# A change to a kernel

A Trainium2 kernel in raw Bass. Each change is traced through the code before it is run; then its result is given, and at the end why.

## The inputs

From the reference program:

~~~python
kernel_name = 'mk_recurrent_d1_jaxref_r4_818ee7'
_drawn_inputs = setup_inputs
def setup_inputs(seed: int=0):
    np.random.seed(seed)
    _w = jnp.asarray
    def _L0_attn_setup():
        import jax, jax.numpy as jnp
        import numpy as np
        THETA_BASE = 10000.0
        def _rope_tables(head_dim, seq_len):
            inv_freq = 1.0 / THETA_BASE ** (jnp.arange(0, head_dim, 2, dtype=jnp.float32) / head_dim)
            pos = jnp.arange(seq_len, dtype=jnp.float32)
            angles = pos[:, None] * inv_freq[None, :]
            angles = jnp.concatenate([angles, angles], axis=1)
            return (jnp.cos(angles), jnp.sin(angles))
        def _apply_rope(x, cos, sin):
            hd = x.shape[-1]
            x1, x2 = (x[..., :hd // 2], x[..., hd // 2:])
            rotated = jnp.concatenate([-x2, x1], axis=-1)
            return x * cos + rotated * sin
        key = jax.random.key(seed)
        ks = jax.random.split(key, 5)
        b, s, d = (2, 512, 256)
        x = jax.random.normal(ks[0], (b, s, d), dtype=jnp.float32)
        scale = 1.0 / np.sqrt(d)
        W_q = jax.random.normal(ks[1], (d, d), dtype=jnp.float32) * scale
        W_k = jax.random.normal(ks[2], (d, d), dtype=jnp.float32) * scale
        W_v = jax.random.normal(ks[3], (d, d), dtype=jnp.float32) * scale
        W_o = jax.random.normal(ks[4], (d, d), dtype=jnp.float32) * scale
        return {'x': x, 'W_q': W_q, 'W_k': W_k, 'W_v': W_v, 'W_o': W_o}
    _L0_attn_in = _L0_attn_setup()
    def _L0_ffn_setup():
        import jax, jax.numpy as jnp
        import numpy as np
        DIM = 256
        MLP_MULT = 4
        NUM_EXPERTS = 8
        EXPERT_HIDDEN = MLP_MULT * DIM // NUM_EXPERTS
        key = jax.random.key(seed)
        k_x, k_r, k_fc, k_pj = jax.random.split(key, 4)
        x = jax.random.normal(k_x, (4, 1024, DIM), dtype=jnp.float32)
        w_router = jax.random.normal(k_r, (NUM_EXPERTS, DIM), dtype=jnp.float32) * (1.0 / np.sqrt(DIM))
        w_fc = jax.random.normal(k_fc, (NUM_EXPERTS, EXPERT_HIDDEN, DIM), dtype=jnp.float32) * (1.0 / np.sqrt(DIM))
        w_proj = jax.random.normal(k_pj, (NUM_EXPERTS, DIM, EXPERT_HIDDEN), dtype=jnp.float32) * (1.0 / np.sqrt(EXPERT_HIDDEN))
        return {'x': x, 'w_router': w_router, 'w_fc': w_fc, 'w_proj': w_proj}
    _L0_ffn_in = _L0_ffn_setup()
    _d = {'L0_attn_x': _L0_attn_in['x'], 'L0_attn_W_q': _L0_attn_in['W_q'], 'L0_attn_W_k': _L0_attn_in['W_k'], 'L0_attn_W_v': _L0_attn_in['W_v'], 'L0_attn_W_o': _L0_attn_in['W_o'], 'L0_ffn_w_router': _L0_ffn_in['w_router'], 'L0_ffn_w_fc': _L0_ffn_in['w_fc'], 'L0_ffn_w_proj': _L0_ffn_in['w_proj']}
    _x0 = _d['L0_attn_x']
    _d['L0_attn_x'] = jax.random.normal(jax.random.fold_in(jax.random.key(seed), 1), (16, 1024, 256), dtype=_x0.dtype)
    del _x0
    return _d
def setup_inputs(seed=0):
    import zlib
    import numpy as np
    out = dict(_drawn_inputs(seed))
    spreads = {}
    factors = {}
    for name, (base, spread) in spreads.items():
        noise = np.random.default_rng([zlib.crc32(name.encode()), seed]).standard_normal(out[name].shape)
        drawn = base * np.exp(spread * noise) if base else spread * noise
        out[name] = jnp.asarray(drawn.astype(out[name].dtype))
    for name, factor in factors.items():
        out[name] = (out[name] * factor).astype(out[name].dtype)
    return out
~~~

## The kernel

This version passes the check below. Parts that the changes do not touch are left out, as marked.

~~~python
from contextlib import ExitStack
import numpy as np
import concourse.bass as bass
from concourse import mybir
F32 = mybir.dt.float32
BF16 = mybir.dt.bfloat16
F32R = mybir.dt.float32r
U32 = mybir.dt.uint32
ALU = mybir.AluOpType
ACT = mybir.ActivationFunctionType
P = 128
B, S, D = 16, 1024, 256
H, HD = 16, 16
E, HID = 8, 128
EPS = 1e-5
GH = 4
NG = H // GH
GW = GH * HD
TOK = 512
SUB = TOK // P
NT = B * S // TOK
TPB = S // TOK
DC = D // P
PARTS = 3
SLOT_Q = (0, 0, 0, 1, 1, 2)
SLOT_K = (0, 1, 2, 0, 1, 0)
KS = len(SLOT_Q) * HD
VW = 2 * HD
LOWEST = -3.0e38
NB = S // P
NS = NT * SUB
BLK = 256
NBLK = B * S // BLK + E
def routing_tables(nc, ctx):
    slot = ctx.enter_context(nc.sbuf_tensor("slot", [P, NS], U32))
    block_expert = ctx.enter_context(nc.sbuf_tensor("block_expert", [P, NBLK], U32))
    return slot, block_expert
def project_phase(nc, ctx, x, w_all, rope, expert_ids, parts_dram, v_dram, xn_dram, xs_dram,
                  tables):
    def sb(name, shape, dt=F32):
        return ctx.enter_context(nc.sbuf_tensor(name, shape, dt))
    def bank(name):
        return ctx.enter_context(nc.psum_tensor(name, [P, 512], F32))
    def sem(name):
        return ctx.enter_context(nc.semaphore(name))
    slot, block_expert = tables
    NQKV = w_all.shape[1]
    XR = 3
# ... lines 49 to 60 left out
    xn = sb("xn", [P, 2, SUB, D])
    xT_hl = [sb(f"xT_{n}", [P, 2, DC, TOK], F32R) for n in ("hi", "lo")]
    rope_c = sb("rope_c", [P, 2, 512])
    rope_s = sb("rope_s", [P, 2, 512])
    RR = 4
    roped = sb("roped", [P, RR, 512])
    rest = sb("rest", [P, RR, 512])
    v_sb = sb("v_sb", [P, 2, NG, SUB, GH * VW])
    parts = sb("parts", [P, 2, 4, PARTS, TOK], BF16)
    zeros = sb("zeros", [P, 4 * D])
    logits = sb("logits", [P, NS, E])
    ids_sb = sb("ids_sb", [P, E])
    ids_low = sb("ids_low", [P, E])
    best = sb("best", [P, NS])
    is_best = sb("is_best", [P, NS, E])
    first_best = sb("first_best", [P, NS])
    onehot = sb("onehot", [P, E, NS], BF16)
    earlier = sb("earlier", [P, P], BF16)
    ones_b = sb("ones_b", [P, P], BF16)
    lower_e = sb("lower_e", [P, E, E])
    sub_total = sb("sub_total", [P, E], BF16)
    before_sub = sb("before_sub", [P, E, NS], BF16)
    block_start = sb("block_start", [P, B * S // BLK])
    block_id = sb("block_id", [P, NBLK])
    exceeds = sb("exceeds", [P, E, B * S // BLK])
    n_blocks = sb("n_blocks", [P, E])
    lower_n = sb("lower_n", [P, E, E])
    first_block = sb("first_block", [P, E])
    end_block = sb("end_block", [P, E])
    first_row = sb("first_row", [P, E])
    past = sb("past", [P, NBLK, E])
    expert = sb("expert", [P, NBLK])
    row_of = sb("row_of", [P, E, NS])
    ps_f = [bank(f"ps_f{i}") for i in range(2)]
    ps_qk = [bank(f"ps_qk{i}") for i in range(2)]
    ps_vr = [bank(f"ps_vr{i}") for i in range(2)]
    ps_m = [bank(f"ps_m{i}") for i in range(2)]
    x_loaded = [sem(f"x_loaded{u}") for u in range(XR)]
    w_loaded = sem("w_loaded")
    tables_loaded = sem("tables_loaded")
    w_hi_cut = sem("w_hi_cut")
    w_lo_cut = sem("w_lo_cut")
    consts_zeroed = sem("consts_zeroed")
    consts_ready = sem("consts_ready")
    zeros_set = sem("zeros_set")
    xs_cleared = sem("xs_cleared")
    stats_done = sem("stats_done")
    var_ready = sem("var_ready")
    rstd_ready = sem("rstd_ready")
    shift_ready = sem("shift_ready")
    xn_ready = sem("xn_ready")
    f_ready = sem("f_ready")
    xT_hi_ready = sem("xT_hi_ready")
    xT_lo_ready = sem("xT_lo_ready")
    vr_ready = sem("vr_ready")
# ... lines 116 to 123 left out
    part2_done = sem("part2_done")
    part3_done = sem("part3_done")
    parts_stored = [sem(f"parts_stored{u}") for u in range(2)]
    v_stored = [sem(f"v_stored{u}") for u in range(2)]
    xn_stored = [sem(f"xn_stored{u}") for u in range(2)]
    route = sem("route")
    totals_ready = sem("totals_ready")
    counts_ready = sem("counts_ready")
    ranks_ready = sem("ranks_ready")
    CLEARS = NBLK * BLK // (4 * P)
    IDENT, ONES, CONSTS = 1, 2, 7
    LAG = 2
    block = ctx.enter_context(nc.Block())
    @block.sync
    def _(sp):
        def load_x(t):
            sp.dma_start(x_sb[:, t % XR], x[t].rearrange("(s p) d -> p s d", p=P)).then_inc(x_loaded[t % XR], 16)
        def store_xn(t):
            sp.dma_start(xn_dram[t], xn[:, t % 2].rearrange("p s d -> p (s d)")).then_inc(xn_stored[t % 2], 16)
        def clear_xs(i):
            sp.dma_start(xs_dram[i * 4 * P:(i + 1) * 4 * P].rearrange("(p a) d -> p (a d)", p=P),
                         zeros[:]).then_inc(xs_cleared, 16)
        load_x(0)
        sp.dma_start(w_all_raw[:], w_all.rearrange("(c p) n -> p c n", p=P)).then_inc(w_loaded, 16)
        load_x(1)
        sp.dma_start(rope_sb[:], rope.rearrange("(j p) a b c -> p j a b c", p=P)).then_inc(tables_loaded, 16)
        sp.dma_start(ids_sb[:], expert_ids).then_inc(tables_loaded, 16)
        load_x(2)
        sp.wait_ge(xn_ready, SUB)
        store_xn(0)
        load_x(3)
        sp.wait_ge(zeros_set, 1)
        for t in range(NT):
            u = t % 2
            if t + 1 < NT:
                sp.wait_ge(xn_ready, SUB * (t + 2))
                store_xn(t + 1)
                if t + 4 < NT:
                    load_x(t + 4)
            for i in range(CLEARS * t // NT, CLEARS * (t + 1) // NT):
                clear_xs(i)
            sp.wait_ge(v_ready, SUB * (t + 1))
            for g in range(NG):
                sp.dma_start(v_dram[t, g], v_sb[:, u, g]).then_inc(v_stored[u], 16)
            sp.wait_ge(part3_done, SUB * (t + 1))
            for blk in range(4):
                sp.dma_start(parts_dram[t, blk].rearrange("a r t -> r a t"),
                             parts[:, u, blk]).then_inc(parts_stored[u], 16)
        for u in range(2):
            sp.wait_ge(v_stored[u], 16 * NG * NT // 2)
            sp.wait_ge(parts_stored[u], 64 * NT // 2)
            sp.wait_ge(xn_stored[u], 16 * NT // 2)
        sp.wait_ge(xs_cleared, 16 * CLEARS)
    @block.gpsimd
    def _(pool):
        def rstd_of(t):
            u = t % 2
            pool.wait_ge(var_ready, 2 * (t + 1))
            if t >= 2:
                pool.wait_ge(xn_ready, SUB * (t - 1))
            nc.gpsimd.tensor_tensor(rstd[:, u], var_eps[:, u], minus_half[:], ALU.pow).then_inc(rstd_ready, 1)
            pool.wait_ge(rstd_ready, t + 1)
            nc.gpsimd.tensor_tensor(shift[:, u], minus_mean[:, u], rstd[:, u], ALU.mult).then_inc(shift_ready, 1)
        nc.gpsimd.memset(ident[:], 0.0).then_inc(consts_zeroed, 1)
        nc.gpsimd.memset(minus_half[:], -0.5).then_inc(consts_zeroed, 1)
        pool.wait_ge(consts_zeroed, 2)
        nc.gpsimd.affine_select(out=ident[:], in_=ident[:], compare_op=ALU.not_equal, fill=1.0, base=0,
                                pattern=[[-1, P]], channel_multiplier=1).then_inc(consts_ready, 1)
        rstd_of(0)
        rstd_of(1)
        nc.gpsimd.memset(zeros[:], 0.0).then_inc(zeros_set, 1)
        nc.gpsimd.memset(v_sb[:], 0.0).then_inc(consts_zeroed, 1)
        nc.gpsimd.memset(earlier[:], 1.0).then_inc(consts_zeroed, 1)
        nc.gpsimd.memset(lower_e[:], 1.0).then_inc(consts_zeroed, 1)
        pool.wait_ge(consts_zeroed, 5)
        ones = v_sb[:].rearrange("p u g s (h c) -> p (u g s h) c", h=GH)[:, :, HD:HD + 1]
        nc.gpsimd.memset(ones, 1.0).then_inc(consts_ready, 1)
        nc.gpsimd.memset(ones_b[:], 1.0).then_inc(consts_ready, 1)
        nc.gpsimd.affine_select(out=earlier[:], in_=earlier[:], compare_op=ALU.is_ge, fill=0.0, base=-1,
                                pattern=[[1, P]], channel_multiplier=-1).then_inc(consts_ready, 1)
        nc.gpsimd.affine_select(out=lower_e[:], in_=lower_e[:], compare_op=ALU.is_ge, fill=0.0, base=-1,
                                pattern=[[1, E], [-1, E]], channel_multiplier=0).then_inc(consts_ready, 1)
        nc.gpsimd.iota(block_start[:], pattern=[[BLK, B * S // BLK]], base=0, channel_multiplier=0,
                       allow_small_or_imprecise_dtypes=True).then_inc(consts_ready, 1)
        nc.gpsimd.iota(block_id[:], pattern=[[1, NBLK]], base=0, channel_multiplier=0,
                       allow_small_or_imprecise_dtypes=True).then_inc(consts_ready, 1)
        def part3(n):
            t, s = divmod(n, SUB)
            pool.wait_ge(part2_done, n + 1)
            nc.gpsimd.tensor_tensor(parts[:, t % 2, :, 2, s * P:(s + 1) * P],
                                    rest[:, n % RR].rearrange("p (b t) -> p b t", b=4),
                                    parts[:, t % 2, :, 1, s * P:(s + 1) * P],
                                    ALU.subtract).then_inc(part3_done, 1)
        for n in range(NS + LAG + 1):
            t, s = divmod(n, SUB)
            if n < NS:
                pool.wait_ge(qk_used, n + 1)
                if n >= RR:
                    pool.wait_ge(qkT_ready, n - RR + 1)
                nc.gpsimd.tensor_tensor(roped[:, n % RR, :], rope_c[:, n % 2, :], rope_s[:, n % 2, :],
                                        ALU.add).then_inc(roped_ready, 1)
                if s == SUB - 1 and t + 2 < NT:
                    rstd_of(t + 2)
            if n > LAG:
                part3(n - LAG - 1)
    @block.scalar
    def _(act):
        def apply(t, s):
            u = t % 2
            act.wait_ge(shift_ready, t + 1)
            if t >= 2:
                act.wait_ge(f_ready, SUB * (t - 1))
                act.wait_ge(xn_stored[u], 16 * (t // 2))
            nc.scalar.activation(xn[:, u, s, :], x_sb[:, t % XR, s, :], ACT.Identity,
                                 bias=shift[:, u, s:s + 1], scale=rstd[:, u, s:s + 1]).then_inc(xn_ready, 1)
        def xT_hi(t):
            act.wait_ge(f_ready, SUB * (t + 1))
            if t >= 2:
                act.wait_ge(qk_ready, SUB * (t - 1))
            for c in range(DC):
                nc.scalar.activation(xT_hl[0][:, t % 2, c, :], ps_f[c][:], ACT.Copy).then_inc(xT_hi_ready, 1)
        for s in range(SUB):
            apply(0, s)
        act.wait_ge(w_loaded, 16)
        nc.scalar.activation(w_all_hl[0][:], w_all_raw[:], ACT.Copy).then_inc(w_hi_cut, 1)
        xT_hi(0)
        act.wait_ge(consts_ready, ONES)
        def part1(n):
            t, s = divmod(n, SUB)
            act.wait_ge(qkT_ready, n + 1)
            if t >= 2:
                act.wait_ge(parts_stored[t % 2], 64 * (t // 2))
            nc.scalar.activation(parts[:, t % 2, :, 0, s * P:(s + 1) * P],
                                 ps_m[n % 2][:].rearrange("p (b t) -> p b t", b=4), ACT.Copy).then_inc(part1_done, 1)
        def part2(n):
            t, s = divmod(n, SUB)
            act.wait_ge(rest_ready, n + 1)
            nc.scalar.activation(parts[:, t % 2, :, 1, s * P:(s + 1) * P],
                                 rest[:, n % RR].rearrange("p (b t) -> p b t", b=4),
                                 ACT.Copy).then_inc(part2_done, 1)
        for n in range(NS + LAG + 1):
            t, s = divmod(n, SUB)
            if n < NS:
                if s == SUB - 1 and t + 1 < NT:
                    xT_hi(t + 1)
                act.wait_ge(vr_ready, n + 1)
                nc.scalar.activation(logits[:, n, :], ps_vr[n % 2][:, D:D + E], ACT.Copy).then_inc(logits_ready, 1)
                if t >= 2:
                    act.wait_ge(v_stored[t % 2], 16 * NG * (t // 2))
                nc.scalar.activation(
                    v_sb[:, t % 2, :, s, :].rearrange("p g (h c) -> p g h c", h=GH)[:, :, :, 0:HD],
                    ps_vr[n % 2][:, 0:D].rearrange("p (g h c) -> p g h c", g=NG, h=GH),
                    ACT.Copy).then_inc(v_ready, 1)
                if s < 2 and t + 1 < NT:
                    apply(t + 1, 2 * s)
                    apply(t + 1, 2 * s + 1)
            if LAG <= n < NS + LAG:
                part1(n - LAG)
            if n > LAG:
                part2(n - LAG - 1)
    @block.vector
    def _(dve):
        STATS = 2 * SUB
        def ln_stats(t, s):
            dve.wait_ge(x_loaded[t % XR], 16 * (t // XR + 1))
            if t >= 2 and s == 0:
                dve.wait_ge(shift_ready, t - 1)
            nc.vector.bn_stats(stats[:, t % 2, s, :], x_sb[:, t % XR, s, :]).then_inc(stats_done, 1)
        def ln_aggregate(t, s):
            dve.wait_ge(stats_done, STATS * t + SUB)
            nc.vector.bn_aggr(mv[:, t % 2, s, :], stats[:, t % 2, s, :]).then_inc(stats_done, 1)
        def ln_variance(t):
            dve.wait_ge(stats_done, STATS * (t + 1))
            nc.vector.tensor_scalar_add(var_eps[:, t % 2], mv[:, t % 2, :, 1], EPS).then_inc(var_ready, 1)
            nc.vector.tensor_scalar(minus_mean[:, t % 2], mv[:, t % 2, :, 0], -1.0, None,
                                    ALU.mult).then_inc(var_ready, 1)
# ... lines 300 to 316 left out
        def groups(ap):
            return ap.rearrange("p (a g c) -> p a g c", a=2, g=NG)
        def table(which, j, lo, hi):
            return rope_sb[:, j, which, :, lo:hi].unsqueeze(2).broadcast_to((P, 2, NG, hi - lo))
        HALF = GW // 2
# ... lines 322 to 354 left out
        dve.wait_ge(logits_ready, NS)
        nc.vector.tensor_reduce(best[:], logits[:], axis=mybir.AxisListType.X, op=ALU.max).then_inc(route, 1)
        nc.vector.tensor_scalar_add(ids_low[:], ids_sb[:], -float(E)).then_inc(route, 1)
        dve.wait_ge(route, 2)
# ... lines 359 to 369 left out
        ROUTED = 6
# ... lines 371 to 388 left out
        dve.wait_ge(route, ROUTED + 6)
        nc.vector.tensor_scalar(first_row[:], first_block[:], float(BLK), None, ALU.mult).then_inc(route, 1)
        nc.vector.tensor_tensor(end_block[:], first_block[:], n_blocks[:], ALU.add).then_inc(route, 1)
        dve.wait_ge(route, ROUTED + 8)
# ... lines 393 to 397 left out
        nc.vector.tensor_tensor(past[:], block_id[:].unsqueeze(2).broadcast_to((P, NBLK, E)),
                                end_block[:].unsqueeze(1).broadcast_to((P, NBLK, E)), ALU.is_ge).then_inc(route, 1)
        dve.wait_ge(route, ROUTED + 11)
        nc.vector.tensor_tensor(row_of[:], row_of[:], onehot[:], ALU.mult).then_inc(route, 1)
# ... lines 402 to 409 left out
    def _(pe):
        def transpose_xn(t, subs):
            for s in subs:
                pe.wait_ge(xn_ready, SUB * t + s + 1)
                if t > 0:
                    pe.wait_ge(xT_lo_ready, DC * t)
                for c in range(DC):
                    mm = nc.tensor.transpose(ps_f[c][:, s * P:(s + 1) * P], xn[:, t % 2, s, c * P:(c + 1) * P],
                                             ident[:])
                mm.then_inc(f_ready, 1)
        PASSES = [(c, i, j) for c in range(DC) for i, j in ((0, 0), (0, 1), (1, 0))]
        def three_passes(out, lhs, rhs):
            for c, i, j in PASSES:
                mm = nc.tensor.matmul(out, lhs(i, c), rhs(j, c), start=((c, i, j) == PASSES[0]),
                                      stop=((c, i, j) == PASSES[-1]))
            return mm
        def transpose_qk(n):
            pe.wait_ge(roped_ready, n + 1)
            if n >= 2:
                pe.wait_ge(rest_ready, n - 1)
            for blk in range(4):
                mm = nc.tensor.transpose(ps_m[n % 2][:, blk * P:(blk + 1) * P], roped[:, n % RR, blk * P:(blk + 1) * P],
                                         ident[:])
            mm.then_inc(qkT_ready, 1)
        pe.wait_ge(consts_ready, IDENT)
        transpose_xn(0, range(SUB))
        pe.wait_ge(w_lo_cut, 1)
        for n in range(NS + LAG):
            t, s = divmod(n, SUB)
            if n < NS:
                pe.wait_ge(xT_lo_ready, DC * (t + 1))
                def x_part(i, c):
                    return xT_hl[i][:, t % 2, c, s * P:(s + 1) * P]
                if n >= 2:
                    pe.wait_ge(v_ready, n - 1)
                three_passes(ps_vr[n % 2][:, 0:D + E], x_part,
                             lambda j, c: w_all_hl[j][:, c, 2 * D:NQKV]).then_inc(vr_ready, 1)
                if n >= 2:
                    pe.wait_ge(qk_used, n - 1)
                three_passes(ps_qk[n % 2][:], x_part, lambda j, c: w_all_hl[j][:, c, 0:2 * D]).then_inc(qk_ready, 1)
                if s in (1, 2) and t + 1 < NT:
                    transpose_xn(t + 1, (2 * s - 2, 2 * s - 1))
            if n >= LAG:
                transpose_qk(n - LAG)
        pe.wait_ge(route, 6)
        pe.wait_ge(consts_ready, CONSTS)
        for e in range(E):
            mm = nc.tensor.matmul(ps_f[0][:, 2 * e:2 * e + 2], onehot[:, e, :], ones_b[:, 0:2], start=True, stop=True)
        mm.then_inc(totals_ready, 1)
        pe.wait_ge(route, 7)
        nc.tensor.matmul(ps_f[1][:, 0:E], ones_b[:], sub_total[:], start=True, stop=True).then_inc(counts_ready, 1)
        pe.wait_ge(route, 8)
        pe.wait_ge(qk_used, NS)
        for j in range(2):
            nc.tensor.matmul(ps_qk[j][:], earlier[:], onehot[:, 4 * j:4 * j + 4, :].rearrange("p e s -> p (e s)"),
                             start=True, stop=False)
            nc.tensor.matmul(ps_qk[j][:], ones_b[:], before_sub[:, 4 * j:4 * j + 4, :].rearrange("p e s -> p (e s)"),
                             start=False, stop=True).then_inc(ranks_ready, 1)
def attention_phase(nc, ctx, parts_dram, v_dram, ctx_dram, xn_dram, xs_dram, token_row):
    def sb(name, shape, dt=F32):
        return ctx.enter_context(nc.sbuf_tensor(name, shape, dt))
    def bank(name, width=512):
        return ctx.enter_context(nc.psum_tensor(name, [P, width], F32))
    def sem(name):
        return ctx.enter_context(nc.semaphore(name))
    N = B * NG
    RING = NG
    KM = KS + PARTS
    HALVES = S // 512
    IB = 512 // P
# ... lines 480 to 487 left out
    max_parts = sb("max_parts", [P, HALVES, PARTS, GH * IB], BF16)
    max_rest = sb("max_rest", [P, HALVES, GH * IB])
    max_T = sb("max_T", [PARTS * GH * IB, HALVES, P], BF16)
    PB = 3
    probs = sb("probs", [P, PB, GH, 512])
    ctx_raw = sb("ctx_raw", [P, HALVES, 512])
    inv_sum = sb("inv_sum", [P, HALVES, IB * GH])
    ctx_out = sb("ctx_out", [P, HALVES, IB, GW])
    xn_sb = sb("xn_sb", [P, 2, SUB, D])
    RB = 4
    ps_rows = bank("ps_rows", RB * 512)
    CB = 3
    ps_cols = [bank(f"ps_cols{i}") for i in range(CB)]
    ps_ctx = bank("ps_ctx")
    a_consts = sem("a_consts")
    a_zeroed = sem("a_zeroed")
    ones_set = sem("ones_set")
    operands_loaded = [sem(f"operands_loaded{r}") for r in range(RING)]
    slot_ready = sem("slot_ready")
# ... lines 507 to 509 left out
    cols_ready = sem("cols_ready")
    exp_done = sem("exp_done")
    masked = sem("masked")
    pv_done = sem("pv_done")
    ctx_copied = sem("ctx_copied")
    inv_ready = sem("inv_ready")
    ctx_stored = [sem(f"ctx_stored{c}") for c in range(HALVES)]
    xn_loaded = [sem(f"xn_loaded{u}") for u in range(2)]
    scattered = [sem(f"scattered{u}") for u in range(2)]
    STEPS = []
    for c in range(HALVES):
        for j in range(IB * (c + 1)):
            q0 = max(P * j, 512 * c)
            STEPS.append((c, j, q0, 512 * (c + 1) - q0, len([s for s in STEPS if s[5]]), q0 == P * j))
    NS = len(STEPS)
    HALF_END = [IB, NS]
    N_DIAG = NB
    ITEMS = [(i, h) for c in range(HALVES) for i in range(IB * (c + 1) - 1, IB * c - 1, -1) for h in range(GH)]
    NI = len(ITEMS)
    MAX_OPS = 4
    HALF_ITEMS = NI // 2
    ORDER = (
# ... lines 532 to 544 left out
    def events():
        rows, maxima = iter(range(NI)), iter((1, 0))
        contexts, steps = iter((1, 0)), iter(range(-1, NS - 1))
        names = {"R": ("row", rows), "M": ("max", maxima), "X": ("ctx", contexts), "V": ("values", steps)}
        return [(k, h, (names[x][0], next(names[x][1]))) for k in range(NS) for h in range(GH) for x in ORDER[k][h]]
    EVENTS = events()
    SMALL = 4
    def happens(what, first, last):
        return not (first and what in (("ctx", 1), ("values", -1)) or last and (what[0] == "row" or what == ("max", 0)))
    def slots(first, last):
        return [(k, h, what) for k, h, what in EVENTS if what[0] != "values" and happens(what, first, last)]
    PRE = NI + 1
    PER = NI + SMALL
    def base(n):
        return PRE if isinstance(n, int) and n == 0 else PRE - 1 + PER * n
    def kind(n):
        return isinstance(n, int) and n == 0, isinstance(n, int) and n == N - 1
    def number(n, what):
        return base(n) + [w for _, _, w in slots(*kind(n))].index(what) + 1
    def place():
        before = [("row", t) for t in range(NI)] + [("max", 0)]
        out, used, at = [], {}, 0
        for whats in [before] + [[w for _, _, w in slots(*f)] for f in
                                 ((True, False), (False, False), (False, False), (False, True))]:
            pos, placed = 0, []
            for what in whats:
# ... lines 571 to 576 left out
                pos += len(banks)
                at += 1
            out.append(placed)
        assert out[2] == out[3]
        return out[0], out[1], out[2], out[4]
    BEFORE, *IN_GROUP = place()
    def placed(n):
        first, last = kind(n)
        return IN_GROUP[0 if first else 2 if last else 1]
    FIRST_EVEN = {True: PRE % 2, False: (PRE - 1) % 2}
    def small_bank(i):
        return ps_rows[:, 512 * i:512 * (i + 1)].bitcast(BF16)
    assert PER % 2 == 0 and (GH * NS) % CB == 0 and NS % PB == 0
    def groups(eng, body):
        for n in range(N):
            body(n, n % RING, n == 0, n == N - 1)
    def ctx_slot(n, c):
        if c == 0:
            return number(n, ("ctx", 0))
        if isinstance(n, int) and n == N - 1:
            return base(n) + len(slots(*kind(n))) + 1
        return number(n + 1, ("ctx", 1))
    block = ctx.enter_context(nc.Block())
    LOAD = 16 * (2 * len(SLOT_Q) + 1)
    SUBS_SCATTERED = NT * SUB // N
    SCATTER_STEP = IB
    @block.sync
    def _(sp):
        def load(b, r):
            done = operands_loaded[r]
            for a, (dst, slots) in enumerate(((q_st[r], SLOT_Q), (k_st[r], SLOT_K))):
                for slot, part in enumerate(slots):
                    src = parts_dram[:, 2 * a + r // 2, part, (r % 2) * GW:(r % 2 + 1) * GW, :].rearrange(
                        "(b c) (d h) t -> b d c (h t)", c=TPB, h=GH)[b]
                    sp.dma_start(dst[slot * HD:(slot + 1) * HD], src).then_inc(done, 16)
            src = v_dram[:, r].rearrange("(b c) p n -> b p c n", c=TPB)[b]
            sp.dma_start(v_st[r][:].rearrange("p (c s) n -> p c (s n)", c=TPB), src).then_inc(done, 16)
        def load_max(n, r, c):
            if c == 1:
                sp.wait_ge(slot_done, number(n, ("max", 1)))
            elif isinstance(n, int) and n == 0:
                sp.wait_ge(slot_done, PRE)
            else:
                sp.wait_ge(slot_done, number(n - 1, ("max", 0)))
            sp.dma_start(q_st[r][KS:KM, c, :], max_T[:, c, :]).then_inc(max_loaded[c], 16)
        def store_ctx(n, b, r, c):
            sp.wait_ge(slot_done, ctx_slot(n, c))
            sp.dma_start(ctx_dram[b * TPB + c, :, :, r * GW:(r + 1) * GW], ctx_out[:, c]).then_inc(ctx_stored[c], 16)
        def load_xn(t):
            sp.dma_start(xn_sb[:, t % 2].rearrange("p s d -> p (s d)"), xn_dram[t]).then_inc(xn_loaded[t % 2], 16)
        for r in range(RING - 1):
            load(0, r)
        load_max(0, 0, 0)
        for t in range(2):
            load_xn(t)
        def group(n, b, r, first, last):
            load_max(n, r, 1)
            r3, b3 = (r + 3) % RING, b + (r + 3) // RING
            if not (isinstance(b3, int) and b3 >= B):
                if not first:
                    sp.wait_ge(pv_done, NS * n)
                load(b3, r3)
            if not first:
                store_ctx(n - 1, b - (1 if r == 0 else 0), (r - 1) % RING, 1)
            store_ctx(n, b, r, 0)
            if not last:
                load_max(n + 1, (r + 1) % RING, 0)
            t = n // SUBS_SCATTERED + 1
            if n % SUBS_SCATTERED == 0 and 2 <= t < NT:
                sp.wait_ge(scattered[t % 2], 16 * SUB * (t // 2))
                load_xn(t)
        for n in range(N - RING):
            group(n, n // RING, n % RING, n == 0, False)
        for r in range(RING):
            group((B - 1) * RING + r, B - 1, r, False, r == RING - 1)
        store_ctx(N - 1, B - 1, RING - 1, 1)
        for c in range(HALVES):
            sp.wait_ge(ctx_stored[c], 16 * N)
    @block.gpsimd
    def _(pool):
        nc.gpsimd.memset(mask[:], 0.0).then_inc(a_zeroed, 1)
        nc.gpsimd.memset(ident_f[:], 0.0).then_inc(a_zeroed, 1)
        nc.gpsimd.memset(ident_b[:], 0.0).then_inc(a_zeroed, 1)
        pool.wait_ge(a_zeroed, 3)
        nc.gpsimd.affine_select(out=mask[:, S - P:S], in_=mask[:, S - P:S], compare_op=ALU.is_ge, fill=LOWEST,
                                base=0, pattern=[[-1, P]], channel_multiplier=1).then_inc(a_consts, 1)
        for m in (ident_f, ident_b):
            nc.gpsimd.affine_select(out=m[:], in_=m[:], compare_op=ALU.not_equal, fill=1.0, base=0,
                                    pattern=[[-1, P]], channel_multiplier=1).then_inc(a_consts, 1)
        pool.wait_ge(a_consts, 3)
        for r in range(RING):
            nc.gpsimd.memset(k_st[r][KS:KM], 1.0).then_inc(ones_set, 1)
        def scatter(n):
            for s in range(SUBS_SCATTERED * n, SUBS_SCATTERED * (n + 1)):
                t, u = s // SUB, s // SUB % 2
                pool.wait_ge(xn_loaded[u], 16 * (t // 2 + 1))
                pool.indirect_dma_start(out=xs_dram[:, :],
                                        out_offset=bass.IndirectOffsetOnAxis(ap=token_row[:, s:s + 1], axis=0),
                                        in_=xn_sb[:, u, s % SUB, :], in_offset=None).then_inc(scattered[u], 16)
        def group(n, r, first, last):
            for k, (c, j, q0, w, diag_before, diag) in enumerate(STEPS):
                if k == SCATTER_STEP:
                    scatter(n)
                if diag:
                    pool.wait_ge(exp_done, GH * (NS * n + k + 1))
                    pool.nop(nofuse=True)
                    tri = probs[:, k % PB, :, 0:P]
                    nc.gpsimd.affine_select(out=tri, in_=tri, compare_op=ALU.is_ge, fill=0.0, base=0,
                                            pattern=[[0, GH], [1, P]], channel_multiplier=-1).then_inc(masked, 1)
        groups(pool, group)
        for u in range(2):
            pool.wait_ge(scattered[u], 16 * NT * SUB // 2)
    @block.scalar
    def _(act):
        def copy_ctx(n, c):
            act.wait_ge(pv_done, NS * n + HALF_END[c])
            if not (isinstance(n, int) and n == 0):
                act.wait_ge(slot_done, ctx_slot(n - 1, c))
            nc.scalar.activation(ctx_raw[:, c, :], ps_ctx[:], ACT.Copy).then_inc(ctx_copied, 1)
        def group(n, r, first, last):
            for k, (c, j, q0, w, diag_before, diag) in enumerate(STEPS):
                if not (first and k < PB):
                    act.wait_ge(pv_done, NS * n + k - PB + 1)
                for h in range(GH):
                    act.wait_ge(cols_ready, GH * (NS * n + k) + h + 1)
                    nc.scalar.activation(probs[:, k % PB, h, 0:w], ps_cols[(GH * k + h) % CB][:, 0:w],
                                         ACT.Exp).then_inc(exp_done, 1)
                if k == 0 and not first:
                    copy_ctx(n - 1, 1)
                if k == HALF_END[0]:
                    copy_ctx(n, 0)
        groups(act, group)
        copy_ctx(N - 1, 1)
    @block.vector
    def _(dve):
        def row_item(t, slot, even, bank, fresh):
# ... lines 713 to 719 left out
            nc.vector.tensor_tensor_reduce(out=dump[:, even, 0:n], in0=ps_rows[:, 512 * bank:512 * bank + n],
                                           in1=mask[:, S - n:S],
                                           scale=1.0, scalar=LOWEST, op0=ALU.add, op1=ALU.max,
                                           accum_out=row_max[:, i // IB, at:at + 1]).then_inc(slot_done, 1)
        def split_max(m, c, i, rows_done, parts_used):
            chain = MAX_OPS * (2 * m + c)
# ... lines 726 to 763 left out
        def group(n, r, first, last):
            whats = [w for _, _, w in slots(first, last)]
            parts_used = None if first else number(n - 1, ("max", 1))
            if last:
                for i in range(MAX_OPS):
                    split_max(n, 1, i, base(n), parts_used)
            half = None if last else whats.index(("row", HALF_ITEMS - 1))
            assert last or whats.index(("max", 1)) >= MAX_OPS and whats.index(("max", 0)) > half + MAX_OPS
            for at, (what, arg) in enumerate(whats):
                slot, bank = base(n) + at, placed(n)[at][0]
                if what == "row":
                    row_item(arg, slot, (at + FIRST_EVEN[first]) % 2, bank, False)
                elif what == "max":
                    copy_max(n + 1 - arg, arg, slot, bank)
                else:
                    normalise(n - arg, arg, slot, bank)
                if not last and at < MAX_OPS:
                    split_max(n, 1, at, base(n), parts_used)
                if not last and half < at <= half + MAX_OPS:
                    split_max(n + 1, 0, at - half - 1, base(n) + half + 1,
                              PRE if first else number(n - 1, ("max", 0)))
# ... lines 785 to 788 left out
    def _(pe):
        def banks_free(slot, distance):
            if distance is not None:
                pe.wait_ge(slot_done, slot - distance + 1)
# ... lines 793 to 835 left out
        transpose_max(0, 0, NI, *BEFORE[NI])
        pe.wait_ge(ones_set, RING)
        def group(n, r, first, last):
            r1 = (r + 1) % RING
            if not last:
                pe.wait_ge(operands_loaded[r1], LOAD * ((n + 1) // RING + 1))
            slot = iter(zip(range(base(n), base(n) + PER), placed(n)))
            for k, (c, j, q0, w, diag_before, diag) in enumerate(STEPS):
                if j == 0:
                    pe.wait_ge(max_loaded[c], 16 * (n + 1))
                for h in range(GH):
                    if not (first and GH * k + h < CB):
                        pe.wait_ge(exp_done, GH * (NS * n + k) + h - CB + 1)
                    nc.tensor.matmul(
                        ps_cols[(GH * k + h) % CB][:, 0:w],
                        k_st[r][:, j // IB, h * 512 + (j % IB) * P:h * 512 + (j % IB + 1) * P],
                        q_st[r][:, c, h * 512 + q0 - 512 * c:(h + 1) * 512],
                        start=True, stop=True).then_inc(cols_ready, 1)
                    for what, arg in [e[2] for e in EVENTS if e[:2] == (k, h) and happens(e[2], first, last)]:
                        if what == "row":
                            at, where = next(slot)
                            row_item(r1, arg, at, *where)
                        elif what == "max":
                            at, where = next(slot)
                            transpose_max(n + 1 - arg, arg, at, *where)
                        elif what == "ctx":
                            at, where = next(slot)
                            transpose_ctx(n - arg, arg, at, *where)
                        elif arg >= 0:
                            values(n, r, arg)
                        else:
                            values(n - 1, (r - 1) % RING, NS - 1)
# ... lines 868 to 872 left out
def expert_output_phase(nc, ctx, xs_dram, w_fc, w_proj, block_expert, g_dram, x, w_o, ctx_dram, token_row, out):
    def sb(name, shape, dt=F32):
        return ctx.enter_context(nc.sbuf_tensor(name, shape, dt))
    def bank(name):
        return ctx.enter_context(nc.psum_tensor(name, [P, 512], F32))
    def sem(name):
        return ctx.enter_context(nc.semaphore(name))
    RING, XS = 4, 8
    CR, XR = 14, 6
    AHEAD = XR - 2
    BS = BLK // P
    W = SUB * D
    ident = sb("ident_t", [P, P])
    xs_sb = sb("xs_sb", [P, XS, BS, D])
    w_all = sb("w_all", [P, E, DC * HID + D])
# ... lines 888 to 929 left out
    def _(sp):
        def rows(dram, n):
            return dram[n * BLK:(n + 1) * BLK].rearrange("(p s) d -> p (s d)", s=BS)
        def load_xs(n):
            sp.dma_start(xs_sb[:, n % XS].rearrange("p s d -> p (s d)"), rows(xs_dram, n))\
                .then_inc(xs_loaded[n % XS], 16)
        def load_ctx(t):
            sp.dma_start(c_sb[:, t % CR], ctx_dram[t]).then_inc(c_loaded[t % CR], 16)
        def load_x(t):
            sp.dma_start(r_sb[:, t % XR].rearrange("p (s d) -> p s d", s=SUB),
                         x[t].rearrange("(s p) d -> p s d", p=P)).then_inc(x_loaded[t % XR], 16)
        for n in range(XS):
            load_xs(n)
            if n == 0:
                for c in range(DC):
                    sp.dma_start(w_all[:, :, c * HID:(c + 1) * HID],
                                 w_fc[c * P:(c + 1) * P].rearrange("p (e h) -> p e h", e=E)).then_inc(weights_loaded, 16)
                sp.dma_start(w_all[:, :, DC * HID:], w_proj).then_inc(weights_loaded, 16)
        for n in range(NBLK):
            if n + XS < NBLK:
                sp.wait_ge(xs_turned, n + 1)
                load_xs(n + XS)
            sp.wait_ge(gated, n + 1)
            sp.dma_start(rows(g_dram, n), g_sb[:, n % RING].rearrange("p s d -> p (s d)"))\
                .then_inc(g_stored[n % RING], 16)
            if n % 4 == 3 and n // 4 < CR:
                load_ctx(n // 4)
            if n == 8:
                sp.dma_start(w_o_sb[:], w_o.rearrange("(c p) n -> p c n", p=P)).then_inc(wo_loaded, 16)
            if n >= NBLK - XR:
                load_x(n - NBLK + XR)
        for t in range(NT):
            n = t + CR
            if n < NT:
                sp.wait_ge(cT_ready, DC * (t + 1))
                load_ctx(n)
            sp.wait_ge(out_ready, 2 * (t + 1))
            sp.dma_start(out[t].rearrange("(s p) d -> p s d", p=P),
                         r_sb[:, t % XR].rearrange("p (s d) -> p s d", s=SUB)).then_inc(out_stored[t % XR], 16)
            n = t + AHEAD
            if XR <= n < NT:
                sp.wait_ge(out_stored[n % XR], 16 * (n // XR))
                load_x(n)
        for r in range(XR):
            sp.wait_ge(out_stored[r], 16 * len(range(r, NT, XR)))
    @block.gpsimd
    def _(pool):
        nc.gpsimd.memset(ident[:], 0.0).then_inc(zeroed, 1)
        pool.wait_ge(zeroed, 1)
        nc.gpsimd.affine_select(out=ident[:], in_=ident[:], compare_op=ALU.not_equal, fill=1.0, base=0,
                                pattern=[[-1, P]], channel_multiplier=1).then_inc(consts, 1)
        pool.wait_ge(weights_loaded, 16 * (DC + 1))
        for n in range(NBLK):
            if n >= RING:
                pool.wait_ge(g_ready, n - RING + 1)
            e = pool.value_load(block_expert[0:1, n:n + 1], min_val=0, max_val=E - 1)
            nc.gpsimd.tensor_copy(w_sb[:, n % RING, :], w_all[:, bass.DynSlice(e, 1), :].rearrange("p e n -> p (e n)"))\
                .then_inc(weights_picked, 1)
        for r in range(RING):
            pool.wait_ge(g_stored[r], 16 * NBLK // RING)
        for t in range(NT):
            r = t % XR
            if t >= XR:
                pool.wait_ge(y_used, 2 * (t - XR + 1))
            for s in range(SUB):
                pool.indirect_dma_start(
                    out=gate[:, r, s, :], out_offset=None, in_=g_dram[:, :],
                    in_offset=bass.IndirectOffsetOnAxis(ap=token_row[:, t * SUB + s:t * SUB + s + 1], axis=0))\
                    .then_inc(gate_loaded[r], 16)
    @block.scalar
    def _(act):
        def halve(n):
            act.wait_ge(h_ready, n + 1)
            if n >= 2:
                act.wait_ge(leaky_done, n - 1)
            nc.scalar.activation(halved[:, n % 2, :], ps_h[n % 2][:, 0:BLK], ACT.Copy, scale=0.5)\
                .then_inc(halved_ready, 1)
        def square(n):
            act.wait_ge(leaky_done, n + 1)
            if n >= 2:
                act.wait_ge(g_ready, n - 1)
            nc.scalar.activation(hidden[:, n % 2, :], leaky[:, n % 2, :], ACT.Square).then_inc(hidden_ready, 1)
        def make_gate(n):
            r = n % RING
            act.wait_ge(g_ready, n + 1)
            if n >= RING:
                act.wait_ge(g_stored[r], 16 * (n // RING))
            nc.scalar.activation(g_sb[:, r].rearrange("p s d -> p (s d)"), ps_g[n % 2][:],
                                 ACT.Silu).then_inc(gated, 1)
        for n in range(NBLK + 1):
            if n < NBLK:
                halve(n)
            if n > 0:
                make_gate(n - 1)
            if n < NBLK:
                square(n)
        for t in range(NT):
            for c in range(DC):
                act.wait_ge(cT_ready, DC * t + c + 1)
                if t >= 2:
                    act.wait_ge(y_ready, 2 * (t - 1))
                nc.scalar.activation(cT[:, t % 2, c, :], ps_cT[t % 2][c][:], ACT.Copy).then_inc(cT_copied, 1)
    @block.vector
    def _(dve):
        def copy_x(n):
            dve.wait_ge(xs_turned, n + 1)
            if n >= 2:
                dve.wait_ge(h_ready, n - 1)
            nc.vector.tensor_copy(xsT[:, n % 2].rearrange("p c t -> p (c t)"), ps_x[n % 2][:]).then_inc(xsT_ready, 1)
        def leak(n):
            dve.wait_ge(halved_ready, n + 1)
            if n >= 2:
                dve.wait_ge(hidden_ready, n - 1)
            nc.vector.tensor_tensor(leaky[:, n % 2, :], ps_h[n % 2][:, 0:BLK], halved[:, n % 2, :],
                                    ALU.max).then_inc(leaky_done, 1)
        for n in range(NBLK + 1):
            if n < NBLK:
                copy_x(n)
            if n > 0:
                leak(n - 1)
        for t in range(NT):
            u, r = t % 2, t % XR
            dve.wait_ge(gate_loaded[r], 16 * SUB * (t // XR + 1))
            g = gate[:, r].rearrange("p s d -> p (s d)")
            for i in range(2):
                cols = slice(512 * i, 512 * (i + 1))
                dve.wait_ge(y_ready, 2 * t + i + 1)
                nc.vector.tensor_tensor(prod[:, u, cols], ps_y[u][i][:], g[:, cols], ALU.mult).then_inc(y_used, 1)
            dve.wait_ge(x_loaded[r], 16 * (t // XR + 1))
            for i in range(2):
                cols = slice(512 * i, 512 * (i + 1))
                dve.wait_ge(y_used, 2 * t + i + 1)
                nc.vector.tensor_tensor(r_sb[:, r, cols], prod[:, u, cols], r_sb[:, r, cols],
                                        ALU.add).then_inc(out_ready, 1)
    @block.tensor
    def _(pe):
# ... lines 1066 to 1122 left out
        pe.wait_ge(wo_loaded, 16)
        pe.wait_ge(xsT_ready, NBLK)
        turn_ctx(0)
        turn_ctx(1)
        pe.wait_ge(leaky_done, NBLK)
        pe.wait_ge(gated, NBLK)
        for t in range(NT):
            project(t)
            if t + 2 < NT:
                turn_ctx(t + 2)
def gated_attention(nc, x, w_all, w_o, w_fc, w_proj, rope, expert_ids, out):
    parts_dram = nc.dram_tensor("parts_dram", (NT, 4, PARTS, P, TOK), BF16, kind="Internal").ap()
    v_dram = nc.dram_tensor("v_dram", (NT, NG, P, SUB * GH * VW), F32, kind="Internal").ap()
    ctx_dram = nc.dram_tensor("ctx_dram", (NT, P, SUB, D), F32, kind="Internal").ap()
    xn_dram = nc.dram_tensor("xn_dram", (NT, P, SUB * D), F32, kind="Internal").ap()
    xs_dram = nc.dram_tensor("xs_dram", (NBLK * BLK, D), F32, kind="Internal").ap()
    g_dram = nc.dram_tensor("g_dram", (NBLK * BLK, D), F32, kind="Internal").ap()
    x_t = x.rearrange("b (u t) d -> (b u) t d", t=TOK)
    out_t = out.rearrange("b (u t) d -> (b u) t d", t=TOK)
    with ExitStack() as whole:
        token_row, block_expert = routing_tables(nc, whole)
        with ExitStack() as ctx:
            project_phase(nc, ctx, x_t, w_all, rope, expert_ids, parts_dram, v_dram, xn_dram, xs_dram,
                          (token_row, block_expert))
        with ExitStack() as ctx:
            attention_phase(nc, ctx, parts_dram, v_dram, ctx_dram, xn_dram, xs_dram, token_row)
        with ExitStack() as ctx:
            expert_output_phase(nc, ctx, xs_dram, w_fc, w_proj, block_expert, g_dram, x_t, w_o, ctx_dram, token_row,
                                out_t)
def rope_table():
    inv = (1.0 / np.float32(10000.0) ** (np.arange(0, HD, 2, dtype=np.float32) / np.float32(HD))).astype(np.float32)
    angle = np.arange(S, dtype=np.float32)[:, None] * inv[None, :]
    cos, sin = np.cos(angle), np.sin(angle)
    cos = np.concatenate([cos, cos], axis=1)
    sin = np.concatenate([-sin, sin], axis=1)
    both = np.stack([cos, sin], axis=1)[:, :, None, :, None]
    scale = np.array([HD ** -0.5, 1.0], np.float32).reshape(1, 1, 2, 1, 1)
    both = np.broadcast_to(both * scale, (S, 2, 2, HD, GH))
    return np.ascontiguousarray(both.reshape(S, 2, 2, GW), dtype=np.float32)
def kernel(**inputs):
    import concourse.bacc as _bacc
    from concourse.bass_utils import run_bass_kernel_spmd as _run
    a = {k: np.asarray(v) for k, v in inputs.items()}
    def group_columns(w):
        return w.reshape(D, NG, GH, HD).transpose(0, 1, 3, 2).reshape(D, D)
    arrays = {
        "x": a["L0_attn_x"],
# ... lines 1170 to 1179 left out
    args = [nc.dram_tensor(k, v.shape, mybir.dt.from_np(v.dtype), kind="ExternalInput").ap()
            for k, v in arrays.items()]
    args.append(nc.dram_tensor("out_0_dram", (B, S, D), F32, kind="ExternalOutput").ap())
# ... lines 1183 to 1186 left out
~~~

## The check

Each version is built for the chip and then run in the instruction-level simulator with its race detector on. The run must end, and the outputs must be finite and agree with the reference within bounds. A version can fail by a data race, a semaphore race, a deadlock, NaN or inf, wrong values, a read of memory that it has not written, or a refusal by the build. The simulator fills memory that was never written with NaN and refuses most reads of bytes that still belong to an earlier tile.

## Change 1, to the kernel above

~~~diff
--- before.py
+++ after.py
@@ -35,7 +35,7 @@
     slot = ctx.enter_context(nc.sbuf_tensor("slot", [P, NS], U32))
     block_expert = ctx.enter_context(nc.sbuf_tensor("block_expert", [P, NBLK], U32))
     return slot, block_expert
-def project_phase(nc, ctx, x, w_all, rope, expert_ids, parts_dram, v_dram, xn_dram, xs_dram,
+def project_phase(nc, ctx, x, w_all, rope, expert_ids, parts_dram, v_dram, xn_dram,
                   tables):
     def sb(name, shape, dt=F32):
         return ctx.enter_context(nc.sbuf_tensor(name, shape, dt))
@@ -67,7 +67,6 @@
     rest = sb("rest", [P, RR, 512])
     v_sb = sb("v_sb", [P, 2, NG, SUB, GH * VW])
     parts = sb("parts", [P, 2, 4, PARTS, TOK], BF16)
-    zeros = sb("zeros", [P, 4 * D])
     logits = sb("logits", [P, NS, E])
     ids_sb = sb("ids_sb", [P, E])
     ids_low = sb("ids_low", [P, E])
@@ -102,8 +101,6 @@
     w_lo_cut = sem("w_lo_cut")
     consts_zeroed = sem("consts_zeroed")
     consts_ready = sem("consts_ready")
-    zeros_set = sem("zeros_set")
-    xs_cleared = sem("xs_cleared")
     stats_done = sem("stats_done")
     var_ready = sem("var_ready")
     rstd_ready = sem("rstd_ready")
@@ -130,7 +127,6 @@
     totals_ready = sem("totals_ready")
     counts_ready = sem("counts_ready")
     ranks_ready = sem("ranks_ready")
-    CLEARS = NBLK * BLK // (4 * P)
     IDENT, ONES, CONSTS = 1, 2, 7
     LAG = 2
     block = ctx.enter_context(nc.Block())
@@ -140,9 +136,6 @@
             sp.dma_start(x_sb[:, t % XR], x[t].rearrange("(s p) d -> p s d", p=P)).then_inc(x_loaded[t % XR], 16)
         def store_xn(t):
             sp.dma_start(xn_dram[t], xn[:, t % 2].rearrange("p s d -> p (s d)")).then_inc(xn_stored[t % 2], 16)
-        def clear_xs(i):
-            sp.dma_start(xs_dram[i * 4 * P:(i + 1) * 4 * P].rearrange("(p a) d -> p (a d)", p=P),
-                         zeros[:]).then_inc(xs_cleared, 16)
         load_x(0)
         sp.dma_start(w_all_raw[:], w_all.rearrange("(c p) n -> p c n", p=P)).then_inc(w_loaded, 16)
         load_x(1)
@@ -152,7 +145,6 @@
         sp.wait_ge(xn_ready, SUB)
         store_xn(0)
         load_x(3)
-        sp.wait_ge(zeros_set, 1)
         for t in range(NT):
             u = t % 2
             if t + 1 < NT:
@@ -160,8 +152,6 @@
                 store_xn(t + 1)
                 if t + 4 < NT:
                     load_x(t + 4)
-            for i in range(CLEARS * t // NT, CLEARS * (t + 1) // NT):
-                clear_xs(i)
             sp.wait_ge(v_ready, SUB * (t + 1))
             for g in range(NG):
                 sp.dma_start(v_dram[t, g], v_sb[:, u, g]).then_inc(v_stored[u], 16)
@@ -173,7 +163,6 @@
             sp.wait_ge(v_stored[u], 16 * NG * NT // 2)
             sp.wait_ge(parts_stored[u], 64 * NT // 2)
             sp.wait_ge(xn_stored[u], 16 * NT // 2)
-        sp.wait_ge(xs_cleared, 16 * CLEARS)
     @block.gpsimd
     def _(pool):
         def rstd_of(t):
@@ -191,7 +180,6 @@
                                 pattern=[[-1, P]], channel_multiplier=1).then_inc(consts_ready, 1)
         rstd_of(0)
         rstd_of(1)
-        nc.gpsimd.memset(zeros[:], 0.0).then_inc(zeros_set, 1)
         nc.gpsimd.memset(v_sb[:], 0.0).then_inc(consts_zeroed, 1)
         nc.gpsimd.memset(earlier[:], 1.0).then_inc(consts_zeroed, 1)
         nc.gpsimd.memset(lower_e[:], 1.0).then_inc(consts_zeroed, 1)
@@ -494,6 +482,7 @@
     inv_sum = sb("inv_sum", [P, HALVES, IB * GH])
     ctx_out = sb("ctx_out", [P, HALVES, IB, GW])
     xn_sb = sb("xn_sb", [P, 2, SUB, D])
+    zeros = sb("zeros", [P, 4 * D])
     RB = 4
     ps_rows = bank("ps_rows", RB * 512)
     CB = 3
@@ -516,6 +505,8 @@
     ctx_stored = [sem(f"ctx_stored{c}") for c in range(HALVES)]
     xn_loaded = [sem(f"xn_loaded{u}") for u in range(2)]
     scattered = [sem(f"scattered{u}") for u in range(2)]
+    zeros_set = sem("zeros_set")
+    xs_cleared = sem("xs_cleared")
     STEPS = []
     for c in range(HALVES):
         for j in range(IB * (c + 1)):
@@ -598,7 +589,12 @@
         return number(n + 1, ("ctx", 1))
     block = ctx.enter_context(nc.Block())
     LOAD = 16 * (2 * len(SLOT_Q) + 1)
-    SUBS_SCATTERED = NT * SUB // N
+    CLEARS = NBLK * BLK // (4 * P)
+    CLEAR_GROUPS = 9
+    CLEARED = CLEARS // CLEAR_GROUPS
+    def subs_scattered(n):
+        at = [NT * SUB * max(m - CLEAR_GROUPS, 0) // (N - CLEAR_GROUPS) for m in (n, n + 1)]
+        return range(*at)
     SCATTER_STEP = IB
     @block.sync
     def _(sp):
@@ -624,9 +620,13 @@
             sp.dma_start(ctx_dram[b * TPB + c, :, :, r * GW:(r + 1) * GW], ctx_out[:, c]).then_inc(ctx_stored[c], 16)
         def load_xn(t):
             sp.dma_start(xn_sb[:, t % 2].rearrange("p s d -> p (s d)"), xn_dram[t]).then_inc(xn_loaded[t % 2], 16)
+        def clear_xs(i):
+            sp.dma_start(xs_dram[i * 4 * P:(i + 1) * 4 * P].rearrange("(p a) d -> p (a d)", p=P),
+                         zeros[:]).then_inc(xs_cleared, 16)
         for r in range(RING - 1):
             load(0, r)
         load_max(0, 0, 0)
+        sp.wait_ge(zeros_set, 1)
         for t in range(2):
             load_xn(t)
         def group(n, b, r, first, last):
@@ -638,13 +638,20 @@
                 load(b3, r3)
             if not first:
                 store_ctx(n - 1, b - (1 if r == 0 else 0), (r - 1) % RING, 1)
+            if n < CLEAR_GROUPS:
+                for i in range(CLEARED // 2):
+                    clear_xs(CLEARED * n + i)
             store_ctx(n, b, r, 0)
             if not last:
                 load_max(n + 1, (r + 1) % RING, 0)
-            t = n // SUBS_SCATTERED + 1
-            if n % SUBS_SCATTERED == 0 and 2 <= t < NT:
-                sp.wait_ge(scattered[t % 2], 16 * SUB * (t // 2))
-                load_xn(t)
+            if n < CLEAR_GROUPS:
+                for i in range(CLEARED // 2, CLEARED):
+                    clear_xs(CLEARED * n + i)
+            for s in subs_scattered(n):
+                t = s // SUB + 2
+                if s % SUB == SUB - 1 and t < NT:
+                    sp.wait_ge(scattered[t % 2], 16 * SUB * (t // 2))
+                    load_xn(t)
         for n in range(N - RING):
             group(n, n // RING, n % RING, n == 0, False)
         for r in range(RING):
@@ -666,8 +673,12 @@
         pool.wait_ge(a_consts, 3)
         for r in range(RING):
             nc.gpsimd.memset(k_st[r][KS:KM], 1.0).then_inc(ones_set, 1)
+        pool.wait_ge(ones_set, RING)
+        nc.gpsimd.memset(zeros[:], 0.0).then_inc(zeros_set, 1)
         def scatter(n):
-            for s in range(SUBS_SCATTERED * n, SUBS_SCATTERED * (n + 1)):
+            if n == CLEAR_GROUPS:
+                pool.wait_ge(xs_cleared, 16 * CLEARS)
+            for s in subs_scattered(n):
                 t, u = s // SUB, s // SUB % 2
                 pool.wait_ge(xn_loaded[u], 16 * (t // 2 + 1))
                 pool.indirect_dma_start(out=xs_dram[:, :],
@@ -1142,7 +1153,7 @@
     with ExitStack() as whole:
         token_row, block_expert = routing_tables(nc, whole)
         with ExitStack() as ctx:
-            project_phase(nc, ctx, x_t, w_all, rope, expert_ids, parts_dram, v_dram, xn_dram, xs_dram,
+            project_phase(nc, ctx, x_t, w_all, rope, expert_ids, parts_dram, v_dram, xn_dram,
                           (token_row, block_expert))
         with ExitStack() as ctx:
             attention_phase(nc, ctx, parts_dram, v_dram, ctx_dram, xn_dram, xs_dram, token_row)
~~~

### Trace

1. The hunks, in order.
- `project_phase` loses the parameter `xs_dram`, and its call loses the argument.
- It loses the SBUF tensor `zeros` (4 KiB a partition), the semaphores `zeros_set` and `xs_cleared`, and `CLEARS`.
- On sync it loses `clear_xs`, the wait on `zeros_set`, the clear loop and the final wait on `xs_cleared`.
- On gpsimd it loses the memset of `zeros`.
- `attention_phase` gains `zeros`, the two semaphores, `CLEARS`, `CLEAR_GROUPS = 9` and `CLEARED`. `subs_scattered(n)` replaces `SUBS_SCATTERED`.
- Sync gains `clear_xs`, a wait on `zeros_set` before the first `load_xn`, two clear loops per group, and a new rule for `load_xn`.
- Gpsimd gains `pool.wait_ge(ones_set, RING)`, the memset of `zeros`, a wait on `xs_cleared` at group 9 and the new range of subtiles.

2. Names and signatures. The printed lines of `project_phase` use `xs_dram` only in `clear_xs`, which is gone. The call now passes nc, ctx, x_t, w_all, rope, expert_ids, four DRAM tensors... counted out, these are `parts_dram, v_dram, xn_dram`, which is three, then the tuple. The definition has the same three followed by `tables`, so positions match. In `attention_phase`, `NS` is rebound to the step count, but the new code uses `NT * SUB`, `NBLK`, `BLK` and `P`, all module constants, and `N`, which is local. Both closures read names bound before they run.

3. What the removed waits ordered in the project phase. Did `sp.wait_ge(zeros_set, 1)` also order the `v_sb` store after its fill? It did not, because the memset of `v_sb` follows the removed memset. The store waits on `v_ready`, whose producer on scalar passes `act.wait_ge(consts_ready, ONES)` first. ONES is 2: the ident select gives 1 and the `ones` memset gives 2, and that memset sits behind `consts_zeroed` 5. The five increments (ident, minus_half, v_sb, earlier, lower_e) never included `zeros`. `load_x(3)` was issued above the removed wait. Nothing else depended on it.

4. How much is cleared. `CLEARS = 72 * 256 // 512` = 36, and `CLEARED` = 4. Group 0 issues clears 0 and 1, then 2 and 3. Group 4 issues 16 to 19. Group 8 issues 32 to 35. The last covers rows up to 36 * 512 = 18432 = NBLK * BLK, so every row of `xs_dram` gets zeros, padding rows included. Each destination view is [128, 1024] fp32 and `zeros` is [P, 1024] fp32, so the shapes agree. The nine groups all lie in the first sync loop, `range(N - RING)` = 0..59.

5. Who writes `zeros` before the clears read it? The gpsimd memset increments `zeros_set` to 1, and `sp.wait_ge(zeros_set, 1)` stands before every `clear_xs`. The pool reaches that memset after `pool.wait_ge(ones_set, RING)`, which its own four memsets of `k_st` meet. No wait on sync work comes before it, so the prologue cannot hang here. No later instruction writes `zeros`. The operand is SBUF and gpsimd may write it.

6. Space. `zeros` adds 4 KiB a partition to the attention phase, in which some declarations are left out (lines 480 to 487). Shapes from uses: the q and k operands are about 8 KiB each times eight, `v_st` about 16 KiB, `probs` 24, `xn_sb` 8, `mask` 4, `dump` about 4, and the ctx tensors 6. That is about 130 KiB, far below the roughly 208 KiB usable that the Trainium skill's SBUF page gives for trn2. The growth of 4 KiB is small against that.

7. Do scatters run only after the clears? `subs_scattered(n)` uses 128 * max(m - 9, 0) // 55. For n = 0..8 both ends are 0, so the range is empty. n = 9 gives 0..1, n = 10 gives 2..3, n = 11 gives 4..5, n = 12 gives 6..8. A middle group, n = 36, gives 128*27//55 = 62 to 128*28//55 = 65, which is 62..64. n = 63 gives 125..127. Consecutive ranges share endpoints, so all 128 subtiles go exactly once. Before the first, at n = 9, the pool executes `pool.wait_ge(xs_cleared, 16 * CLEARS)` = 576. That is the full sum of 36 DMAs. The Trainium skill's DMA page warns that a partial count on a shared semaphore proves nothing; 576 can be reached only when all have landed. The write-after-write on `xs_dram` is ordered.

8. Can that wait hang? The pool blocks at group 9, k = 4. Sync must finish group 8's last clears, which stand behind `store_ctx(8, .., 0)` and `load_max(9, .., 0)`. Those need vector slots of group 8. By then the pool has already issued every mask of group 8 and the diagonals k = 0..3 of group 9, so nothing in group 8 needs the blocked pool. Sync's waits are met and 576 arrives.

9. The `xn_sb` ring. Tiles 0 and 1 are loaded in the prologue. In group 10, s = 3 gives t = 2: sync waits `scattered[0]` for 64, which is subtiles 0..3, then loads slot 0. In group 12, s = 7 gives t = 3 and waits `scattered[1]` for 64. Later, s = 11 in group 14 gives t = 4 with `scattered[0]` 128, the sum of tiles 0 and 2. The last load is s = 119, t = 31, wait `scattered[1]` 64 * 15 = 960, and tiles 1, 3, .., 29 number 15. s = 123 and s = 127 give t = 32 and 33, which `t < NT` drops.

10. Could a count be met early by other DMAs? Tile t cannot be scattered before its load, and its load follows this wait, so the count is exactly the sum of the older tiles. Slot reuse is ordered. On the pool side, `xn_loaded[u]` at 16 * (t // 2 + 1) also counts one load at a time per slot, since the next load needs the current tile's scatters complete.

11. New question: sync in group n now waits for scatters of the same group n, where the old rule waited for earlier groups. Can this close a cycle? The pool issues them at k = 4 of group n after `exp_done` for k up to 3. These need `max_loaded[0]` for group n, sent in group n - 1, and operands loaded earlier. Sync's wait stands at the end of group n, after `load_max(n, r, 1)`, both context stores and `load_max(n + 1, .., 0)`. Could a scatter in the same group need the tile being loaded? s = 4q + 3 triggers tile q + 2, first used at subtile 4q + 8 = s + 5, and a group holds at most 3 subtiles. No cycle exists.

12. End of phase. The pool waits `scattered[u]` for 16 * 32 * 4 / 2 = 1024, matching 64 scatters a slot. Sync no longer waits on `xs_cleared`, so could a clear be in flight when `zeros` bytes are reused by the expert phase? The pool's 576 wait happens at group 9, and the pool ends its program later, so all clears have landed before the block ends. The readers, `load_xs`, follow in the next block.

13. Vector context buffers. The clears sit between context stores on the sync queue, but `ctx_stored`, `operands_loaded` and `max_loaded` receive no new increments. Their counts are unchanged. `copy_max`, `normalise`, `split_max` and the transposes are partly left out and untouched.

14. Weighing. No fault was found in coverage, order, counts or space. The riskiest new access is the first indirect scatter into `xs_dram` at group 9 against the 36 clears; `pool.wait_ge(xs_cleared, 16 * CLEARS)` closes it. The same-group wait on `scattered` is second and is closed by the s + 5 distance. The forecast is a pass.

Verdict before the run: it passes the check (chance of passing: 93 in 100).

### Result

The version passed the check. It also gave the right result on a Trainium2 chip.

## Why change 1 passed

A near version failed with a data race:

~~~text
RaceCondition: Serialization hazard (Pool instruction with Q7 core 0 writing SBUF partitions 96-111 then Pool instruction with Q7 core 6 writing SBUF partitions 96-111): the earlier instruction is Pool instruction #347 and engine Pool is only synchronized with Pool instructions through #343 when the current instruction issues; two Q7 cores both reading, or both writing, the same 16 SBUF partitions at the same time can corrupt data and hang the Pool engine (seen on trn2 hardware). Make the Pool engine wait for the earlier instruction's completion before it issues the current one.
Earlier instruction:
[cut]
~~~

From that version to this one:

~~~diff
--- before.py
+++ after.py
@@ -674,4 +674,5 @@
         for r in range(RING):
             nc.gpsimd.memset(k_st[r][KS:KM], 1.0).then_inc(ones_set, 1)
+        pool.wait_ge(ones_set, RING)
         nc.gpsimd.memset(zeros[:], 0.0).then_inc(zeros_set, 1)
         def scatter(n):
~~~

The weak spot is a pair of neighbours on Pool. `KS = len(SLOT_Q) * HD` is 96 and `KM = KS + PARTS` is 99, so each `nc.gpsimd.memset(k_st[r][KS:KM], 1.0)` starts at partition 96. The Q7 cores are counted from the operand's start partition, so core 0 writes there. The added `nc.gpsimd.memset(zeros[:], 0.0)` starts at partition 0 over 128 partitions, so core 6 writes 96-111. The byte ranges differ, so no data dependency asks for a wait. The rule comes from the message: two cores both writing the same 16 partitions at once can corrupt data and hang Pool. The GPSIMD page of the Trainium skill agrees that consecutive Pool instructions are no barrier between cores.

The passing version has `pool.wait_ge(ones_set, RING)` between them. The near version differs only by lacking it. Its message names core 0, then core 6, on partitions 96-111, with Pool synchronized only through #343 while #347 is the earlier writer. #347 is likely the last of the four `k_st` memsets. The four need no wait among themselves for this rule, since all start at 96.

The clears are ordered separately: 36 DMAs give 576, and `pool.wait_ge(xs_cleared, 16 * CLEARS)` precedes the first scatter at group 9.

The trace in hindsight. The forecast was right. The pass rests on steps 5, 7, 8, 9 and 11; recounting gives 36 clears, scatter ranges 0..1 at n = 9 and 125..127 at n = 63, and a last slot wait of 960, all as written. Step 2 miscounts the DRAM arguments but corrects itself to three. The gap is in step 5: it quotes `pool.wait_ge(ones_set, RING)` only to show that it cannot hang, not for the core 0 and core 6 overlap it prevents, and step 14 names another access as riskiest. Step 6 rested on left-out declarations and step 13 on left-out helpers; the simulator and chip passes settle the fit and the output there.

To carry over. When a change adds a Pool compute instruction, compare its start partition with those of Pool instructions not yet waited for: different starts can put two Q7 cores on the same 16 partitions even in unrelated tensors, so look for a completion wait between them.
